# A change to a kernel

A Trainium2 kernel in Tile for eight cores. Each change is traced through the code before it is run; then its result is given, and at the end why.

## The inputs

From the reference program:

~~~python
kernel_name = 'mk_recurrent_d1_jaxref_r8_2ecb94'
~~~

The reference program's inputs, by name, type and shape, before any split over the cores:

~~~text
L0_attn_hidden_states: bfloat16 [8, 512, 256]
L0_attn_q_a_w: bfloat16 [192, 256]
L0_attn_q_a_ln_w: bfloat16 [192]
L0_attn_q_b_w: bfloat16 [3072, 192]
L0_attn_kv_a_w: bfloat16 [128, 256]
L0_attn_kv_a_ln_w: bfloat16 [64]
L0_attn_kv_b_w: bfloat16 [4096, 64]
L0_attn_o_w: bfloat16 [256, 2048]
L0_ffn_w1: bfloat16 [8, 256, 1024]
L0_ffn_b1: bfloat16 [8, 1024]
L0_ffn_w2: bfloat16 [8, 1024, 256]
L0_ffn_b2: bfloat16 [8, 256]
~~~

## The kernel

This version passes the check below. Lines that stand in the diff are not repeated here, as marked.

~~~python
import ml_dtypes
import numpy as np
import concourse.bass as bass
from concourse import mybir
G8 = [list(range(8))]
CORES = ("core_a", "core_b", "hbm")
BF = mybir.dt.bfloat16
FH = mybir.dt.float16
F32 = mybir.dt.float32
ACT = mybir.ActivationFunctionType
ALU = mybir.AluOpType
AX = mybir.AxisListType
NEG = -1.0e30
def input_shard_spec():
    return {
        "L0_attn_hidden_states": (CORES, None, None),
        "L0_attn_q_b_w": (CORES, None),
        "L0_attn_kv_b_w": (CORES, None),
        "L0_attn_o_w": (None, CORES),
        "L0_ffn_w1": (CORES, None, None),
        "L0_ffn_b1": (CORES, None),
        "L0_ffn_w2": (CORES, None, None),
        "L0_ffn_b2": (CORES, None),
    }
def _tables():
    inv = 1.0 / 10000.0 ** (np.arange(0, 64, 2, dtype=np.float64) / 64)
    ang = np.outer(inv, np.arange(512))
    return np.concatenate([np.tile(np.cos(ang), (4, 1)), np.tile(np.sin(ang), (4, 1))], 1).astype(np.float16)
def _merge(*lists):
    keyed = [((k + 0.5) / len(l), i, k, f) for i, l in enumerate(lists) for k, f in enumerate(l)]
    for _, _, _, f in sorted(keyed, key=lambda e: e[:3]):
        f()
def kernel(tc, ins, outs):
    nc = tc.nc
    with (
        tc.sbuf_pool(name="sb", bufs=1) as sb,
        tc.sbuf_pool(name="wk", bufs=2) as wk,
        tc.psum_pool(name="pg", bufs=2) as pg,
        tc.psum_pool(name="pst", bufs=2) as pst,
        tc.psum_pool(name="po", bufs=2) as po,
        tc.manual_schedule(),
    ):
        _body(tc, nc, ins, outs[0], sb, wk, pg, pst, po)
def _body(tc, nc, ins, out, sb, wk, pg, pst, po):
    x = ins["L0_attn_hidden_states"]
    qaw, qln, qbw = ins["L0_attn_q_a_w"], ins["L0_attn_q_a_ln_w"], ins["L0_attn_q_b_w"]
    kvaw, kvln, kvbw = ins["L0_attn_kv_a_w"], ins["L0_attn_kv_a_ln_w"], ins["L0_attn_kv_b_w"]
    ow = ins["L0_attn_o_w"]
    w1, b1, w2, b2 = ins["L0_ffn_w1"], ins["L0_ffn_b1"], ins["L0_ffn_w2"], ins["L0_ffn_b2"]
    V, S, T, P = nc.vector, nc.scalar, nc.tensor, nc.gpsimd
    const = nc.inline_tensor(_tables(), name="consts")
    g_send = nc.dram_tensor("g_send", [8, 64 * 256], BF)
    g_recv = nc.dram_tensor("g_recv", [8, 64 * 256], BF)
    xs = sb.tile([128, 4, 256], BF, name="xs")
    qb_n = sb.tile([128, 2, 192], BF, name="qb_n")
    qb_r = sb.tile([128, 192], BF, name="qb_r")
    kvb = sb.tile([128, 4, 64], BF, name="kvb")
    owt = sb.tile([128, 2, 256], BF, name="owt")
# ... lines 59 to 70 stand in the diff
    nc.scalar.dma_start(out=qb_n[:], in_=qbv[:, 0:128, :].rearrange("h d q -> d h q"))
    nc.sync.dma_start(out=xs[:, 2:4, :], in_=xv[:, 2:4, :])
    nc.scalar.dma_start(out=kvb[:], in_=kvbw.rearrange("(s d) c -> d s c", d=128))
    nc.sync.dma_start(out=qb_r[0:64, :], in_=qbv[0, 128:192, :])
    nc.sync.dma_start(out=qb_r[64:128, :], in_=qbv[1, 128:192, :])
# ... lines 76 to 132 stand in the diff
    pw = pst.tile([128, 2, 512], F32, name="st_w", tag="st_")
    for h in range(2):
# ... lines 135 to 197 stand in the diff
    pkk = pst.tile([128, 2, 512], F32, name="st_k", tag="st_")
    for i in range(2):
        for c in range(2):
            T.matmul(pkk[:, i, :], lhsT=kvT[:, c, 128 * i : 128 * i + 128], rhs=xT[:, :, c, :], start=c == 0, stop=c == 1)
    pqq = pst.tile([128, 2, 512], F32, name="st_qa", tag="st_")
# ... lines 203 to 394 stand in the diff
~~~

## The check

Each version is built for the chip and then run in the instruction-level simulator with its race detector on. The run must end, and the outputs must be finite and agree with the reference within bounds. A version can fail by a data race, a semaphore race, a deadlock, NaN or inf, wrong values, a read of memory that it has not written, or a refusal by the build. The simulator fills memory that was never written with NaN and refuses most reads of bytes that still belong to an earlier tile. Tile gives a tile its slot at its first write; tiles of one tag take their slots in the order in which the code first writes them, while other ready work may be reordered; a deadlock over slots is found when the kernel is built. The race detector takes semaphore waits and drains, with what follows from them, as order. Queue order serves between TensorE's matmuls and transposes, except in the row-tile case below; on another engine it does not order a compute instruction's write after an earlier compute instruction's read, whatever the distance. It also counts as data races, when nothing orders them, two engines on one PSUM bank and 32-partition quadrant, reads included; two matmuls from different row tiles of one tiling mode into one bank and quadrant; and two Pool instructions in which different Q7 cores both read or both write the same 16 partitions, the cores being counted from each operand's start partition. A wait on an engine's compute instruction covers its earlier compute instructions. Most reads of SBUF or PSUM bytes last written under another tensor's name are refused, padding included.

## Change 1, to the kernel above

~~~diff
--- before.py
+++ after.py
@@ -59,12 +59,39 @@
     qa = sb.tile([128, 2, 256], BF, name="qa")
     kva = sb.tile([128, 256], BF, name="kva")
     vec = sb.tile([16, 128], BF, name="vec")
-    b2b = sb.tile([128, 256], BF, name="b2b")
+    b2z = sb.tile([128, 256], BF, name="b2z")
     w1t = sb.tile([128, 2, 1024], BF, name="w1t")
     w2t = sb.tile([128, 8, 256], BF, name="w2t")
     cs = sb.tile([128, 1024], FH, name="cs")
     cos, sin = cs[:, 0:512], cs[:, 512:1024]
+    epsln = sb.tile([128, 1], F32, name="epsln")
+    epsrm = sb.tile([128, 1], F32, name="epsrm")
+    lnsc = sb.tile([128, 1], F32, name="lnsc")
+    identB = sb.tile([128, 128], BF, name="identB")
+    ident = sb.tile([128, 128], FH, name="identH")
+    mask = sb.tile([128, 512], BF, name="mask")
+    row0 = sb.tile([128, 128], BF, name="row0")
+    o192 = sb.tile([128, 2, 128], FH, name="o192")
+    o64 = sb.tile([128, 128], FH, name="o64")
+    EWa = sb.tile([128, 8, 256], FH, name="EWa")
+    EWb = sb.tile([128, 8, 256], FH, name="EWb")
+    EWo = sb.tile([128, 8, 256], FH, name="EWo")
     S.preload_act_table_set("natural_log_exp_and_others")
+    V.memset(identB[:], 1.0)
+    V.memset(b2z[:], 0.0)
+    V.memset(epsln[:], 1e-5)
+    V.memset(epsrm[:], 1e-6)
+    V.memset(lnsc[:], float(-0.5 * np.log(192.0)))
+    V.memset(mask[:], 0.0)
+    V.memset(o192[:], 1.0 / 192)
+    V.memset(o192[64:128, 1, :], 0.0)
+    V.memset(o64[:], 1.0 / 64)
+    V.memset(o64[64:128, :], 0.0)
+    V.memset(row0[:], 0.0)
+    V.memset(row0[0:1, :], 1.0)
+    P.affine_select(identB[:], identB[:], [[-1, 128]], ALU.is_equal, 0.0, base=0, channel_multiplier=1)
+    P.tensor_copy(ident[:], identB[:])
+    P.affine_select(mask[:, 384:512], mask[:, 384:512], [[-1, 128]], ALU.is_ge, NEG, base=0, channel_multiplier=1)
     xv = x[0].rearrange("(t p) f -> p t f", p=128)
     qbv = qbw.rearrange("(h d) q -> h d q", h=2)
     nc.sync.dma_start(out=xs[:, 0:2, :], in_=xv[:, 0:2, :])
@@ -76,57 +103,26 @@
     nc.scalar.dma_start(out=qa[:, 0, :], in_=qaw[0:128, :])
     nc.scalar.dma_start(out=qa[0:64, 1, :], in_=qaw[128:192, :])
     nc.sync.dma_start(out=kva[:], in_=kvaw[:, :])
-    nc.scalar.dma_start(out=owt[:], in_=ow.rearrange("(c p) d -> p c d", p=128))
     nc.sync.dma_start(out=vec[0:8, :], in_=b1[0].rearrange("(a b) -> a b", a=8))
     nc.sync.dma_start(out=vec[8:11, 0:64], in_=qln.rearrange("(a b) -> a b", a=3))
     nc.sync.dma_start(out=vec[11:12, 0:64], in_=kvln[:].unsqueeze(0))
     nc.sync.dma_start(out=cs[:], in_=const[:, :])
     nc.sync.dma_start(out=w1t[:], in_=w1[0].rearrange("(c p) f -> p c f", p=128))
-    nc.sync.dma_start(out=b2b[:], in_=b2[0:1, :].broadcast_to([128, 256]))
+    nc.sync.dma_start(out=b2z[0:1, :], in_=b2[0:1, :])
     nc.sync.dma_start(out=w2t[:], in_=w2[0].rearrange("(c p) f -> p c f", p=128))
-    epsln = sb.tile([128, 1], F32, name="epsln")
-    epsrm = sb.tile([128, 1], F32, name="epsrm")
-    lnsc = sb.tile([128, 1], F32, name="lnsc")
-    identB = sb.tile([128, 128], BF, name="identB")
-    ident = sb.tile([128, 128], FH, name="identH")
-    mask = sb.tile([128, 512], BF, name="mask")
-    triT = sb.tile([128, 128], BF, name="triT")
-    sel = sb.tile([128, 16, 128], FH, name="sel")
-    o192 = sb.tile([128, 2, 128], FH, name="o192")
-    o64 = sb.tile([128, 128], FH, name="o64")
-    EWa = sb.tile([128, 8, 256], FH, name="EWa")
-    EWb = sb.tile([128, 8, 256], FH, name="EWb")
-    EWo = sb.tile([128, 8, 256], FH, name="EWo")
-    V.memset(identB[:], 1.0)
-    P.affine_select(identB[:], identB[:], [[-1, 128]], ALU.is_equal, 0.0, base=0, channel_multiplier=1)
-    V.memset(sel[:], 1.0)
-    P.tensor_copy(ident[:], identB[:])
-    P.affine_select(sel[:], sel[:], [[-1, 16], [0, 128]], ALU.is_equal, 0.0, base=0, channel_multiplier=1)
-    V.memset(epsln[:], 1e-5)
-    V.memset(epsrm[:], 1e-6)
-    V.memset(lnsc[:], float(-0.5 * np.log(192.0)))
-    V.memset(mask[:], 0.0)
-    V.memset(triT[:], 0.0)
-    V.memset(o192[:], 1.0 / 192)
-    V.memset(o192[64:128, 1, :], 0.0)
-    V.memset(o64[:], 1.0 / 64)
-    V.memset(o64[64:128, :], 0.0)
-    V.memset(EWb[64:128, :, :], 0.0)
-    P.affine_select(mask[:, 384:512], mask[:, 384:512], [[-1, 128]], ALU.is_ge, NEG, base=0, channel_multiplier=1)
-    P.affine_select(triT[:], triT[:], [[1, 128]], ALU.is_ge, NEG, base=0, channel_multiplier=-1)
+    nc.sync.dma_start(out=owt[:], in_=ow.rearrange("(c p) d -> p c d", p=128))
     xn = sb.tile([128, 4, 256], FH, name="xn")
     xT = sb.tile([128, 8, 2, 64], FH, name="xT")
     xF = sb.tile([128, 8, 2, 64], FH, name="xF")
     mv = sb.tile([128, 4, 2], F32, name="mv")
     rs = sb.tile([128, 4], F32, name="rs")
+    st = sb.tile([128, 4, 6], F32, name="st")
     for t in range(4):
-        st = wk.tile([128, 6], F32, name="st")
-        V.bn_stats(st[:], xs[:, t, :])
-        V.bn_aggr(mv[:, t, :], st[:])
+        V.bn_stats(st[:, t, :], xs[:, t, :])
+    for t in range(4):
+        V.bn_aggr(mv[:, t, :], st[:, t, :])
     S.activation(rs[:], mv[:, :, 1], ACT.Ln, bias=epsln[:])
     S.activation(rs[:], rs[:], ACT.Exp, scale=-0.5)
-    for t in range(4):
-        V.tensor_scalar(xn[:, t, :], xs[:, t, :], mv[:, t, 0:1], rs[:, t : t + 1], ALU.subtract, ALU.mult)
     WGa = sb.tile([128, 256], FH, name="WGa")
     WGb = sb.tile([64, 256], FH, name="WGb")
     WGo = sb.tile([128, 256], FH, name="WGo")
@@ -135,63 +131,49 @@
         T.matmul(pw[:, 0, 64 * h : 64 * h + 64], lhsT=qb_n[:, h, 0:128], rhs=kvb[:, 2 * h, :], start=True, stop=True)
     for h in range(2):
         T.matmul(pw[0:64, 0, 128 + 64 * h : 192 + 64 * h], lhsT=qb_n[:, h, 128:192], rhs=kvb[:, 2 * h, :], start=True, stop=True)
-    S.copy(WGa[:, 0:128], pw[:, 0, 0:128])
-    S.copy(WGb[:, 0:128], pw[0:64, 0, 128:256])
     pr = pg.tile([128, 1024], BF, name="gb", tag="g")
     T.transpose(pr[:, 0:128], qb_r[:, 0:128], identB[:])
     T.transpose(pr[0:64, 128:256], qb_r[:, 128:192], identB[:])
+    for t in range(4):
+        V.tensor_scalar(xn[:, t, :], xs[:, t, :], mv[:, t, 0:1], rs[:, t : t + 1], ALU.subtract, ALU.mult)
+    S.copy(WGa[:, 0:128], pw[:, 0, 0:128])
+    S.copy(WGb[:, 0:128], pw[0:64, 0, 128:256])
     for dst, src in ((WGa[:, 128:256], pr[:, 0:128]), (WGb[:, 128:256], pr[0:64, 128:256])):
         S.copy(dst.rearrange("p (a h j) -> p h a j", a=2, h=2), src.rearrange("p (h a j) -> p h a j", h=2, a=2))
-    for c in range(2):
-        px = po.tile([128, 1024], FH, name="o_x", tag="o")
-        for t in range(4):
-            T.transpose(px[:, 128 * t : 128 * t + 128], xn[:, t, 128 * c : 128 * c + 128], ident[:])
-        V.tensor_copy(xT[:, :, c, :], px[:, 0:512].rearrange("p (s f) -> p s f", s=8))
-    pt = pg.tile([128, 1024], BF, name="gb2", tag="g")
-    for h in range(2):
-        for c in range(2):
-            T.transpose(pt[:, 256 * h + 128 * c : 256 * h + 128 * c + 128], owt[:, c, 128 * h : 128 * h + 128], identB[:])
-    owT = sb.tile([128, 2, 256], BF, name="owT")
-    S.copy(owT[:].rearrange("p a b -> p (a b)"), pt[:, 0:512])
-    pwo = pst.tile([128, 2, 512], F32, name="st_wo", tag="st_")
-    for h in range(2):
-        T.matmul(pwo[64 * h : 64 * h + 64, 0, 0:256], lhsT=kvb[:, 2 * h + 1, :], rhs=owT[:, h, :], start=True, stop=True)
-    S.activation(WGo[:], pwo[:, 0, 0:256], ACT.Copy, scale=0.5)
-    fold = "p s c f -> p s (c f)"
-    with tc.collective(replica_groups=G8, shared_outs=[EWa[:], EWb[:], EWo[:], xF[:]], sems=3) as cc:
-        r0, r1, r2 = cc.sems
-        gather = "R p f -> S p R f"
-        n0 = cc.remote_dma_broadcast_einops(EWa[:], WGa[:], remote_sem=r0, repeat=gather)
-        n0 += cc.remote_dma_broadcast_einops(EWb[0:64], WGb[:], remote_sem=r0, repeat=gather)
-        n1 = cc.remote_dma_broadcast_einops(xF[:].rearrange(fold), xT[:].rearrange(fold), remote_sem=r1, rearrange="R p S f -> S p R f")
-        n2 = cc.remote_dma_broadcast_einops(EWo[:], WGo[:], remote_sem=r2, repeat=gather)
-        cc.wait_inc(r1, n1, acquire=[xF[:]])
-        cc.wait_inc(r0, n0, acquire=[EWa[:], EWb[:]])
-        cc.wait_inc(r2, n2, acquire=[EWo[:]])
     qaT = sb.tile([128, 2, 256], FH, name="qaT")
     kvT = sb.tile([128, 2, 256], FH, name="kvT")
     pk = pg.tile([128, 1024], BF, name="gb5", tag="g")
     for c in range(2):
         T.transpose(pk[:, 128 * c : 128 * c + 128], kva[:, 128 * c : 128 * c + 128], identB[:])
+    for c in range(2):
+        T.transpose(pk[:, 512 + 192 * c : 512 + 192 * c + 128], qa[:, 0, 128 * c : 128 * c + 128], identB[:])
+        T.transpose(pk[:, 512 + 192 * c + 128 : 512 + 192 * c + 192], qa[0:64, 1, 128 * c : 128 * c + 128], identB[0:64, 0:64])
+    pxs = []
+    for c in range(2):
+        px = po.tile([128, 1024], FH, name="o_x", tag="o")
+        pxs.append(px)
+        for t in range(4):
+            T.transpose(px[:, 128 * t : 128 * t + 128], xn[:, t, 128 * c : 128 * c + 128], ident[:])
+    V.tensor_copy(xT[:, :, 0, :], pxs[0][:, 0:512].rearrange("p (s f) -> p s f", s=8))
+    V.tensor_copy(xT[:, :, 1, :], pxs[1][:, 0:512].rearrange("p (s f) -> p s f", s=8))
     pkv = pk[:, 0:256].rearrange("p (c f) -> p c f", c=2)
     V.tensor_copy(kvT[:, :, 0:128], pkv)
     V.tensor_copy(kvT[:, :, 128:192], pkv[:, :, 0:64])
     V.tensor_scalar(kvT[:, :, 192:224], pkv[:, :, 96:128], -1.0, None, ALU.mult)
     V.tensor_copy(kvT[:, :, 224:256], pkv[:, :, 64:96])
-    pq = pg.tile([128, 1024], BF, name="gb4", tag="g")
-    for c in range(2):
-        T.transpose(pq[:, 192 * c : 192 * c + 128], qa[:, 0, 128 * c : 128 * c + 128], identB[:])
-        T.transpose(pq[:, 192 * c + 128 : 192 * c + 192], qa[0:64, 1, 128 * c : 128 * c + 128], identB[0:64, 0:64])
-    pqv = pq[:, 0:384].rearrange("p (c f) -> p c f", c=2)
+    pqv = pk[:, 512:896].rearrange("p (c f) -> p c f", c=2)
     S.copy(qaT[:, :, 0:192], pqv)
     S.copy(qaT[:, :, 192:256], pqv[:, :, 128:192])
-    pv = pg.tile([128, 512], F32, name="gv", tag="g")
-    T.matmul(pv[:, 0:8], lhsT=vec[0:8, :], rhs=identB[0:8, 0:8], start=True, stop=True)
-    for half, col, src in ((0, 8, 8), (1, 8, 9), (0, 9, 10), (1, 9, 10), (0, 10, 11)):
-        T.matmul(pv[64 * half : 64 * half + 64, col : col + 1], lhsT=vec[0:12, 0:64], rhs=identB[0:12, src : src + 1], start=True, stop=True)
-    vecT = sb.tile([128, 16], F32, name="vecT")
-    V.tensor_copy(vecT[:, 0:10], pv[:, 0:10])
-    V.tensor_copy(vecT[0:64, 10:11], pv[0:64, 10:11])
+    V.memset(EWb[64:128, :, :], 0.0)
+    fold = "p s c f -> p s (c f)"
+    gather = "R p f -> S p R f"
+    with tc.collective(replica_groups=G8, shared_outs=[EWa[:], EWb[:], xF[:]], sems=2) as cc:
+        r0, r1 = cc.sems
+        n0 = cc.remote_dma_broadcast_einops(EWa[:], WGa[:], remote_sem=r0, repeat=gather)
+        n0 += cc.remote_dma_broadcast_einops(EWb[0:64], WGb[:], remote_sem=r0, repeat=gather)
+        n1 = cc.remote_dma_broadcast_einops(xF[:].rearrange(fold), xT[:].rearrange(fold), remote_sem=r1, rearrange="R p S f -> S p R f")
+        cc.wait_inc(r0, n0, acquire=[EWa[:], EWb[:]])
+        cc.wait_inc(r1, n1, acquire=[xF[:]])
     KT = sb.tile([128, 512], FH, name="KT")
     CV = sb.tile([128, 4, 66], FH, name="CV")
     cq = sb.tile([128, 2, 512], FH, name="cq")
@@ -203,192 +185,220 @@
     for a in range(2):
         for c in range(2):
             T.matmul(pqq[:, a, :], lhsT=qaT[:, c, 128 * a : 128 * a + 128], rhs=xT[:, :, c, :], start=c == 0, stop=c == 1)
+    pv = pg.tile([128, 512], F32, name="gv", tag="g")
+    T.matmul(pv[:, 0:8], lhsT=vec[0:8, :], rhs=identB[0:8, 0:8], start=True, stop=True)
+    for half, col, src in ((0, 8, 8), (1, 8, 9), (0, 9, 10), (1, 9, 10), (0, 10, 11)):
+        T.matmul(pv[64 * half : 64 * half + 64, col : col + 1], lhsT=vec[0:12, 0:64], rhs=identB[0:12, src : src + 1], start=True, stop=True)
+    vecT = sb.tile([128, 16], F32, name="vecT")
+    V.tensor_copy(vecT[:, 0:10], pv[:, 0:10])
+    V.tensor_copy(vecT[0:64, 10:11], pv[0:64, 10:11])
+    tk = wk.tile([128, 2, 512], FH, name="tk")
+    V.tensor_tensor(tk[64:128, 0, :], pkk[64:128, 0, :], cos[64:128, :], ALU.mult)
+    V.tensor_tensor(tk[64:128, 1, :], pkk[64:128, 1, :], sin[64:128, :], ALU.mult)
     sqk = wk.tile([128, 512], FH, name="sqk")
     S.activation(sqk[:], pkk[:, 0, :], ACT.Square)
     sqq = wk.tile([128, 2, 512], FH, name="sqq")
     S.activation(sqq[:], pqq[:], ACT.Square)
-    pss = pg.tile([128, 512], F32, name="g7", tag="g")
+    psq = po.tile([128, 512], F32, name="o_q", tag="o")
+    pss = po.tile([128, 512], F32, name="o_k", tag="o")
     T.matmul(pss[:], lhsT=o64[:], rhs=sqk[:], start=True, stop=True)
-    psq = pg.tile([128, 512], F32, name="g9", tag="g")
     for a in range(2):
         T.matmul(psq[:], lhsT=o192[:, a, :], rhs=sqq[:, a, :], start=a == 0, stop=a == 1)
     rk = wk.tile([128, 512], F32, name="rk")
+    rq = wk.tile([128, 512], F32, name="rq")
     S.activation(rk[0:64, :], pss[0:64, :], ACT.Ln, bias=epsrm[0:64])
     S.activation(rk[0:64, :], rk[0:64, :], ACT.Exp, scale=-0.5)
-    rq = wk.tile([128, 512], F32, name="rq")
     S.activation(rq[:], psq[:], ACT.Ln, bias=epsrm[:])
     S.activation(rq[:], rq[:], ACT.Exp, scale=-0.5, bias=lnsc[:])
-    tk = wk.tile([128, 2, 512], FH, name="tk")
-    V.tensor_tensor(tk[64:128, 0, :], pkk[64:128, 0, :], cos[64:128, :], ALU.mult)
-    V.tensor_tensor(tk[64:128, 1, :], pkk[64:128, 1, :], sin[64:128, :], ALU.mult)
     V.tensor_tensor(KT[64:128, :], tk[64:128, 0, :], tk[64:128, 1, :], ALU.add)
     V.scalar_tensor_tensor(KT[0:64, :], pkk[0:64, 0, :], vecT[0:64, 10:11], rk[0:64, :], ALU.mult, ALU.mult)
     for a in range(2):
         V.scalar_tensor_tensor(cq[:, a, :], pqq[:, a, :], vecT[:, 8 + a : 9 + a], rq[:], ALU.mult, ALU.mult)
     V.memset(CV[:, :, 64:66], 1.0)
-    hT = sb.tile([128, 8, 512], BF, name="hT")
-    g2 = sb.tile([128, 4, 256], BF, name="g2")
-    yb = sb.tile([128, 4, 256], BF, name="yb")
-    yt = sb.tile([128, 4, 256], BF, name="yt")
-    for f in range(8):
-        if f % 2 == 0:
-            ph = pst.tile([128, 2, 512], F32, name="st_h", tag="st_")
-        for c in range(2):
-            T.matmul(ph[:, f % 2, :], lhsT=w1t[:, c, 128 * f : 128 * f + 128], rhs=xF[:, :, c, :], start=c == 0, stop=c == 1)
-        S.activation(hT[:, f, :], ph[:, f % 2, :], ACT.Gelu, bias=vecT[:, f : f + 1])
-    pcv = pg.tile([128, 4, 64], FH, name="gb8", tag="g")
-    for j in range(4):
-        T.transpose(pcv[:, j, :], KT[0:64, 128 * j : 128 * j + 128], ident[0:64, 0:64])
-    V.tensor_copy(CV[:, :, 0:64], pcv[:])
-    pf = pst.tile([128, 2, 512], F32, name="st_b", tag="st_")
-    for i in range(4):
-        pfi = pf[:, i // 2, 256 * (i % 2) : 256 * (i % 2) + 256]
-        for f in range(8):
-            T.matmul(pfi, lhsT=hT[:, f, 128 * i : 128 * i + 128], rhs=w2t[:, f, :], start=f == 0, stop=f == 7)
-        V.tensor_tensor(yb[:, i, :], pfi, b2b[:], ALU.add)
-    S.activation(yt[:], yb[:], ACT.Tanh, scale=0.5)
-    V.scalar_tensor_tensor(g2[:], yt[:], 1.0, yb[:], ALU.add, ALU.mult)
-    nc.sync.dma_start(out=g_send[:, :].rearrange("(b s) (c f) -> (s c) b f", s=2, c=64), in_=g2[:])
-    with tc.collective(replica_groups=G8, shared_outs=[g_recv[:, :]], sems=1) as cc:
-        (r,) = cc.sems
-        n = cc.remote_dma_broadcast_einops(
-            g_recv[:, :].rearrange("s c -> (s c)"), g_send[:, :].rearrange("s c -> (s c)"),
-            remote_sem=r, rearrange="R (S c) -> S (R c)")
-        cc.wait_inc(r, n, acquire=[g_recv[:, :]])
-    gg = sb.tile([128, 4, 256], BF, name="gg")
-    Q = sb.tile([128, 16, 512], FH, name="Q")
     EWx = sb.tile([128, 2, 2, 8, 64], FH, name="EWx")
     for a, E in enumerate((EWa, EWb)):
         V.tensor_copy(EWx[:, a].rearrange("p k r f -> p r k f"), E[:, :, 128:256].rearrange("p r (k f) -> p r k f", k=2))
+    def values():
+        pcv = pg.tile([128, 4, 64], FH, name="gb8", tag="g")
+        for j in range(4):
+            T.transpose(pcv[:, j, :], KT[0:64, 128 * j : 128 * j + 128], ident[0:64, 0:64])
+        V.tensor_copy(CV[:, :, 0:64], pcv[:])
+    owT = sb.tile([128, 2, 256], BF, name="owT")
+    def out_weights():
+        pt = pg.tile([128, 1024], BF, name="gb2", tag="g")
+        for h in range(2):
+            for c in range(2):
+                T.transpose(pt[:, 256 * h + 128 * c : 256 * h + 128 * c + 128], owt[:, c, 128 * h : 128 * h + 128], identB[:])
+        V.tensor_copy(owT[:].rearrange("p a b -> p (a b)"), pt[:, 0:512])
+    def out_weights2():
+        pwo = pg.tile([128, 512], F32, name="gwo", tag="g")
+        for h in range(2):
+            T.matmul(pwo[64 * h : 64 * h + 64, 0:256], lhsT=kvb[:, 2 * h + 1, :], rhs=owT[:, h, :], start=True, stop=True)
+        V.tensor_scalar(WGo[:], pwo[:, 0:256], 0.5, None, ALU.mult)
+        with tc.collective(replica_groups=G8, shared_outs=[EWo[:]], sems=1) as cc:
+            (r,) = cc.sems
+            n = cc.remote_dma_broadcast_einops(EWo[:], WGo[:], remote_sem=r, repeat=gather)
+            cc.wait_inc(r, n, acquire=[EWo[:]])
+    hT = sb.tile([128, 8, 512], BF, name="hT")
+    g2 = sb.tile([128, 4, 256], BF, name="g2")
+    yt = sb.tile([128, 4, 256], BF, name="yt")
+    gg = sb.tile([128, 4, 256], BF, name="gg")
+    def ffn1(f):
+        def go():
+            ph = pg.tile([128, 512], F32, name="g_h", tag="g")
+            for c in range(2):
+                T.matmul(ph[:], lhsT=w1t[:, c, 128 * f : 128 * f + 128], rhs=xF[:, :, c, :], start=c == 0, stop=c == 1)
+            S.activation(hT[:, f, :], ph[:], ACT.Gelu, bias=vecT[:, f : f + 1])
+        return go
+    def ffn2(k):
+        def go():
+            pf = po.tile([128, 512], F32, name="o_f", tag="o")
+            for i in range(2):
+                pfi = pf[:, 256 * i : 256 * i + 256]
+                T.matmul(pfi, lhsT=row0[:], rhs=b2z[:], start=True, stop=False)
+                for f in range(8):
+                    T.matmul(pfi, lhsT=hT[:, f, 256 * k + 128 * i : 256 * k + 128 * i + 128], rhs=w2t[:, f, :], start=False, stop=f == 7)
+            yk = yt[:, 2 * k : 2 * k + 2, :].rearrange("p a b -> p (a b)")
+            S.activation(yk, pf[:], ACT.Tanh, scale=0.5)
+            V.scalar_tensor_tensor(g2[:, 2 * k : 2 * k + 2, :].rearrange("p a b -> p (a b)"), yk, 1.0, pf[:], ALU.add, ALU.mult)
+        return go
+    def send_gate():
+        nc.sync.dma_start(out=g_send[:, :].rearrange("(b s) (c f) -> (s c) b f", s=2, c=64), in_=g2[:])
+        with tc.collective(replica_groups=G8, shared_outs=[g_recv[:, :]], sems=1) as cc:
+            (r,) = cc.sems
+            n = cc.remote_dma_broadcast_einops(
+                g_recv[:, :].rearrange("s c -> (s c)"), g_send[:, :].rearrange("s c -> (s c)"),
+                remote_sem=r, rearrange="R (S c) -> S (R c)")
+            cc.wait_inc(r, n, acquire=[g_recv[:, :]])
+    Q = sb.tile([128, 16, 512], FH, name="Q")
+    ropes = [sb.tile([128, 2, 2, 512], FH, name="ropes%d" % k) for k in range(2)]
     def project(dst, w):
         for a in range(2):
             T.matmul(dst, lhsT=w(a), rhs=cq[:, a, :], start=a == 0, stop=a == 1)
-    def queries(G):
-        pab = pst.tile([128, 2, 512], F32, name="st_q", tag="st_")
-        for k in range(2):
-            project(pab[:, k, :], lambda a: EWx[:, a, k, 2 * G : 2 * G + 2, :].rearrange("p r f -> p (r f)"))
-        ab = wk.tile([128, 2, 512], FH, name="ab")
-        S.copy(ab[:], pab[:])
-        pn = pst.tile([128, 2, 512], F32, name="st_n", tag="st_")
-        for k in range(2):
-            project(pn[:, k, :], lambda a: (EWa, EWb)[a][:, 2 * G + k, 0:128])
-        tt = wk.tile([128, 4, 512], FH, name="tt")
-        o12 = wk.tile([128, 2, 512], FH, name="o12")
-        V.tensor_tensor(tt[:, 0:2, :], ab[:], cos.unsqueeze(1).broadcast_to([128, 2, 512]), ALU.mult)
-        V.tensor_tensor(tt[:, 2:4, :], ab[:], sin.unsqueeze(1).broadcast_to([128, 2, 512]), ALU.mult)
-        V.tensor_tensor(o12[:, 0, :], tt[:, 0, :], tt[:, 3, :], ALU.subtract)
-        V.tensor_tensor(o12[:, 1, :], tt[:, 1, :], tt[:, 2, :], ALU.add)
-        for hh in range(4):
+    def rope(G):
+        def go():
+            pab = pst.tile([128, 2, 512], F32, name="st_q", tag="st_")
             for k in range(2):
-                nc.sync.dma_start(out=Q[64 + 32 * k : 96 + 32 * k, 4 * G + hh, :], in_=o12[32 * hh : 32 * hh + 32, k, :])
-        Qv = Q[:, 4 * G : 4 * G + 4, :].rearrange("p (r h) q -> p r h q", h=2)
-        S.copy(Qv[0:64, :, 0, :], pn[0:64, :, :])
-        V.tensor_copy(Qv[0:64, :, 1, :], pn[64:128, :, :])
-    ms, mTs, PTs, OTs = {}, {}, {}, {}
-    def f_max(u, h):
-        t, g = u
+                project(pab[:, k, :], lambda a: EWx[:, a, k, 2 * G : 2 * G + 2, :].rearrange("p r f -> p (r f)"))
+            ab = wk.tile([128, 2, 512], FH, name="ab")
+            S.copy(ab[:], pab[:])
+            tt = wk.tile([128, 4, 512], FH, name="tt")
+            o12 = ropes[G // 2][:, :, G % 2, :]
+            V.tensor_tensor(tt[:, 0:2, :], ab[:], cos.unsqueeze(1).broadcast_to([128, 2, 512]), ALU.mult)
+            V.tensor_tensor(tt[:, 2:4, :], ab[:], sin.unsqueeze(1).broadcast_to([128, 2, 512]), ALU.mult)
+            V.tensor_tensor(o12[:, 0, :], tt[:, 0, :], tt[:, 3, :], ALU.subtract)
+            V.tensor_tensor(o12[:, 1, :], tt[:, 1, :], tt[:, 2, :], ALU.add)
+        return go
+    def place(k2):
+        def go():
+            Qg = Q[:].rearrange("p (g h) q -> p g h q", h=4)
+            for hh in range(4):
+                for k in range(2):
+                    nc.sync.dma_start(out=Qg[64 + 32 * k : 96 + 32 * k, 2 * k2 : 2 * k2 + 2, hh, :], in_=ropes[k2][32 * hh : 32 * hh + 32, k, :, :])
+        return go
+    def nope(G):
+        def go():
+            pn = pst.tile([128, 2, 512], F32, name="st_n", tag="st_")
+            for k in range(2):
+                project(pn[:, k, :], lambda a: (EWa, EWb)[a][:, 2 * G + k, 0:128])
+            Qv = Q[:, 4 * G : 4 * G + 4, :].rearrange("p (r h) q -> p r h q", h=2)
+            S.copy(Qv[0:64, :, 0, :], pn[0:64, :, :])
+            V.tensor_copy(Qv[0:64, :, 1, :], pn[64:128, :, :])
+        return go
+    items = [(t, p) for t in (3, 2, 1, 0) for p in range(8)]
+    sc, pr_, pts, os_ = {}, {}, {}, {}
+    def s_max(n):
+        t, p = items[n]
         kn = 128 * (t + 1)
-        def go():
-            if h == 0:
-                m = ms[u] = wk.tile([128, 128], F32, name="m")
-                V.memset(m[:], 0.0)
-            m = ms[u]
-            H = 8 * g + h
-            pS = pg.tile([128, 512], F32, name="g11", tag="g")
-            T.matmul(pS[:, 0:kn], lhsT=Q[:, H, 128 * t : 128 * t + 128], rhs=KT[:, 0:kn], start=True, stop=True)
-            junk = wk.tile([128, 512], BF, name="junk")
-            V.tensor_tensor_reduce(junk[:, 0:kn], pS[:, 0:kn], mask[:, 512 - kn : 512], 1.0, -3.0e38, ALU.add, ALU.max, m[:, H : H + 1])
-        return go
-    def f_mt(u):
-        def go():
-            nm = wk.tile([128, 128], FH, name="nm")
-            V.tensor_scalar(nm[:], ms[u][:], -1.0, None, ALU.mult)
-            pm = po.tile([128, 1024], FH, name="o5", tag="o")
-            T.transpose(pm[:, 0:128], nm[:], ident[:])
-            mT = mTs[u] = wk.tile([128, 128], FH, name="mT")
-            V.tensor_copy(mT[:], pm[:, 0:128])
-        return go
-    def f_exp(u, j):
-        t, g = u
-        st = {}
-        def bank(b):
-            def go():
-                if b == 0:
-                    st["p"] = pst.tile([128, 2, 512], F32, name="st_s", tag="st_")
-                if j == t and b == 0:
-                    PTs[u] = wk.tile([128, 4, 8, 128], FH, name="PT")
-                pT = st["p"]
-                h0 = 8 * g + 4 * b
-                T.matmul(pT[:, b, :], lhsT=KT[:, 128 * j : 128 * j + 128], rhs=Q[:, h0 : h0 + 4, 128 * t : 128 * t + 128], start=True, stop=False)
-                if j == t:
-                    T.matmul(pT[:, b, :], lhsT=identB[:], rhs=triT[:].unsqueeze(1).broadcast_to([128, 4, 128]), start=False, stop=False)
-                for h in range(4):
-                    T.matmul(pT[:, b, 128 * h : 128 * h + 128], lhsT=sel[:, h0 + h, :], rhs=mTs[u][:], start=False, stop=h == 3)
-                if b == 1:
-                    S.activation(PTs[u][:, j, :, :].rearrange("p h q -> p (h q)"), pT[:].rearrange("p b q -> p (b q)"), ACT.Exp)
-            return go
-        return [bank(0), bank(1)]
-    def f_pv(u, g4):
-        t, g = u
-        st = {}
-        def part(k):
-            def go():
-                if g4 == 0 and k == 0:
-                    st_ = OTs.setdefault(u, {})
-                    st_["O"] = wk.tile([128, 8, 64], FH, name="O")
-                    st_["rc"] = wk.tile([128, 8], F32, name="rc")
-                if k == 0:
-                    st["p"] = po.tile([128, 4, 66], F32, name="o6", tag="o")
-                pO = st["p"]
-                for h in (2 * k, 2 * k + 1):
-                    for j in range(t + 1):
-                        T.matmul(pO[:, h, :], lhsT=PTs[u][:, j, 4 * g4 + h, :], rhs=CV[:, j, :], start=j == 0, stop=j == t)
-                if k == 1:
-                    O, rc = OTs[u]["O"], OTs[u]["rc"]
-                    hs = slice(4 * g4, 4 * g4 + 4)
-                    V.reciprocal(rc[:, hs], pO[:, :, 64])
-                    V.tensor_tensor(O[:, hs, :], pO[:, :, 0:64], rc[:, hs].unsqueeze(2).broadcast_to([128, 4, 64]), ALU.mult)
-            return go
-        return [part(0), part(1)]
-    def f_ot(u):
-        def go():
-            O = OTs[u]["O"]
-            OT = OTs[u]["OT"] = wk.tile([128, 4, 128], FH, name="OT", bufs=3)
-            pOT = po.tile([128, 8, 128], FH, name="o7", tag="o")
-            for r in range(4):
-                T.transpose(pOT[:, r, :], O[:, 2 * r : 2 * r + 2, :].rearrange("p a c -> p (a c)"), ident[:])
-            V.tensor_copy(OT[:], pOT[:, 0:4, :])
-        return go
-    def f_y(t):
-        def go():
-            pY = po.tile([128, 512], F32, name="o8", tag="o")
-            for r in range(8):
-                T.matmul(pY[:, 0:256], lhsT=OTs[t, r // 4]["OT"][:, r % 4, :], rhs=EWo[:, r, :], start=r == 0, stop=r == 7)
-            ys = wk.tile([128, 256], F32, name="ys")
-            yo = sb.tile([128, 256], BF, name="yo%d" % t)
-            V.tensor_tensor(ys[:], pY[:, 0:256], gg[:, t, :], ALU.mult)
-            V.tensor_tensor(yo[:], ys[:], xs[:, t, :], ALU.add)
-            ya = sb.tile([128, 8, 256], BF, name="ya%d" % t)
-            with tc.collective(replica_groups=G8, shared_outs=[ya[:]], sems=1) as cc:
-                (r_,) = cc.sems
-                n = cc.remote_dma_broadcast_einops(ya[:], yo[:], remote_sem=r_, repeat="R p f -> S p R f")
-                cc.wait_inc(r_, n, acquire=[ya[:]])
-            nc.sync.dma_start(out=out[:, 128 * t : 128 * t + 128, :].rearrange("b p f -> p b f"), in_=ya[:])
-        return go
-    units = [(t, g) for t in (3, 2, 1, 0) for g in range(2)]
-    def maxes(u):
-        return [f_max(u, h) for h in range(8)] + [f_mt(u)]
-    for G in range(4):
-        queries(G)
+        pS = pst.tile([128, 2, 512], F32, name="st_s", tag="st_")
+        neg = wk.tile([128, 2, 512], F32, name="neg", bufs=3)
+        nm = wk.tile([128, 2], F32, name="nm", bufs=3)
+        sc[n] = (neg, nm)
+        for i in range(2):
+            T.matmul(pS[:, i, 0:kn], lhsT=Q[:, 2 * p + i, 128 * t : 128 * t + 128], rhs=KT[:, 0:kn], start=True, stop=True)
+        for i in range(2):
+            V.tensor_tensor_reduce(neg[:, i, 0:kn], pS[:, i, 0:kn], mask[:, 512 - kn : 512], -1.0, 3.0e38, ALU.add, ALU.min, nm[:, i : i + 1])
+    def s_exp(n):
+        t, p = items[n]
+        kn = 128 * (t + 1)
+        neg, nm = sc.pop(n)
+        pp = pr_[n] = wk.tile([128, 2, 512], FH, name="pp", bufs=3)
+        for i in range(2):
+            S.activation(pp[:, i, 0:kn], neg[:, i, 0:kn], ACT.Exp, scale=-1.0, bias=nm[:, i : i + 1])
+    def s_tr(n):
+        t, p = items[n]
+        pp = pr_.pop(n)
+        w = 128 * (t + 1)
+        ptp = pg.tile([128, 1024], FH, name="g_t", tag="g")
+        for i in range(2):
+            for j in range(t + 1):
+                T.transpose(ptp[:, i * w + 128 * j : i * w + 128 * j + 128], pp[:, i, 128 * j : 128 * j + 128], ident[:])
+        pt_ = pts[n] = wk.tile([128, 1024], FH, name="pt_", bufs=3)
+        if n % 3 == 2:
+            S.copy(pt_[:, 0 : 2 * w], ptp[:, 0 : 2 * w])
+        else:
+            V.tensor_copy(pt_[:, 0 : 2 * w], ptp[:, 0 : 2 * w])
+    def s_pv(n):
+        t, p = items[n]
+        w = 128 * (t + 1)
+        pt_ = pts.pop(n)
+        if p % 2 == 0:
+            os_["p"] = po.tile([128, 4, 66], F32, name="o6", tag="o")
+        if p % 4 == 0:
+            os_[t, p // 4] = wk.tile([128, 8, 64], FH, name="O")
+            os_["rc"] = wk.tile([128, 8], F32, name="rc")
+        pO, O, rc = os_["p"], os_[t, p // 4], os_["rc"]
+        for i in range(2):
+            for j in range(t + 1):
+                T.matmul(pO[:, 2 * (p % 2) + i, :], lhsT=pt_[:, i * w + 128 * j : i * w + 128 * j + 128], rhs=CV[:, j, :], start=j == 0, stop=j == t)
+        if p % 2 == 1:
+            hs = slice(4 * (p // 2 % 2), 4 * (p // 2 % 2) + 4)
+            V.reciprocal(rc[:, hs], pO[:, :, 64])
+            V.tensor_tensor(O[:, hs, :], pO[:, :, 0:64], rc[:, hs].unsqueeze(2).broadcast_to([128, 4, 64]), ALU.mult)
+    def s_out(n):
+        t, p = items[n]
+        if p % 4 != 3:
+            return
+        half = p // 4
+        O = os_[t, half]
+        OT = os_["OT%d" % half] = wk.tile([128, 4, 128], FH, name="OT", bufs=3)
+        pOT = po.tile([128, 8, 128], FH, name="o7", tag="o")
+        for r in range(4):
+            T.transpose(pOT[:, r, :], O[:, 2 * r : 2 * r + 2, :].rearrange("p a c -> p (a c)"), ident[:])
+        S.copy(OT[:], pOT[:, 0:4, :])
+        if half == 0:
+            return
+        pY = po.tile([128, 512], F32, name="o8", tag="o")
+        for r in range(8):
+            T.matmul(pY[:, 0:256], lhsT=os_["OT%d" % (r // 4)][:, r % 4, :], rhs=EWo[:, r, :], start=r == 0, stop=r == 7)
+        ys = wk.tile([128, 256], F32, name="ys")
+        yo = sb.tile([128, 256], BF, name="yo%d" % t)
+        V.tensor_tensor(ys[:], pY[:, 0:256], gg[:, t, :], ALU.mult)
+        V.tensor_tensor(yo[:], ys[:], xs[:, t, :], ALU.add)
+        ya = sb.tile([128, 8, 256], BF, name="ya%d" % t)
+        with tc.collective(replica_groups=G8, shared_outs=[ya[:]], sems=1) as cc:
+            (r_,) = cc.sems
+            n_ = cc.remote_dma_broadcast_einops(ya[:], yo[:], remote_sem=r_, repeat=gather)
+            cc.wait_inc(r_, n_, acquire=[ya[:]])
+        nc.sync.dma_start(out=out[:, 128 * t : 128 * t + 128, :].rearrange("b p f -> p b f"), in_=ya[:])
+    ffn1(0)()
+    ffn1(1)()
+    values()
+    out_weights()
+    _merge([ffn1(f) for f in range(2, 8)], [rope(0), rope(1), place(0), nope(0), nope(1)])
+    out_weights2()
+    _merge([ffn2(0), ffn2(1)], [rope(2), rope(3), place(1), nope(2), nope(3)])
+    send_gate()
     nc.sync.dma_start(out=gg[:], in_=g_recv[:, :].rearrange("(t s) (c f) -> (s c) t f", s=2, c=64))
-    _merge(maxes(units[0]))
-    for i in range(len(units) + 1):
-        a = maxes(units[i + 1]) if i + 1 < len(units) else []
-        b = [f for j in range(units[i][0], -1, -1) for f in f_exp(units[i], j)] if i < len(units) else []
-        c = []
-        if i >= 1:
-            u = units[i - 1]
-            c = f_pv(u, 0) + f_pv(u, 1) + [f_ot(u)]
-            if u[1] == 1:
-                c.append(f_y(u[0]))
-        _merge(b, c, a)
+    N = len(items)
+    for n in range(N + 5):
+        if n < N:
+            s_max(n)
+        if 2 <= n < N + 2:
+            s_tr(n - 2)
+        if 1 <= n < N + 1:
+            s_exp(n - 1)
+        if 3 <= n < N + 3:
+            s_pv(n - 3)
+        if 4 <= n < N + 4:
+            s_out(n - 4)
~~~

### Trace

1. Hunks in order.
   - Constants and memsets move to the front. `b2b` becomes `b2z`, `row0` is new, and `triT` and `sel` go.
   - `owt` moves to the sync queue, and `b2z[0:1, :]` takes the bias row.
   - `st` becomes one `[128, 4, 6]` tile, and the `xn` writes move later.
   - The `qa` transposes move into `pk`, both `px` tiles are filled before their copies, and EWo leaves the first collective (now two semaphores).
   - `pss` and `psq` move to tag "o". The FFN, query and output-weight work become closures, the query work and most of the FFN's under `_merge`.
   - `ropes` replaces `o12`. Softmax goes from a transposed-score form to a row form using `neg`, `nm`, `pp`, `ptp`, `pt_`, in a five-stage loop.

2. Constants. `V.memset(identB[:], 1.0)` precedes the Pool select, then `P.tensor_copy(ident[:], identB[:])`. All Pool operands start at partition 0, so each Q7 core meets only its own 16 partitions. `mask` is zeroed, then its last 128 columns keep p - k >= 0, which is causal for query p and key k. No reader of `triT`, `sel` or `b2b` remains in the new lines.

3. Is the bias matmul sound? `b2z` is zero except row 0, and `row0` is zero except row 0, which is one. So `lhsT=row0[:], rhs=b2z[:]` gives b2[n] on all 128 rows. The DMA into `b2z[0:1, :]` comes after the memset as a tracked overwrite, and all 128 partitions are written.

4. In ffn2, `pf` holds two groups in one bank. Group i=0 issues start=True, then eight matmuls with start=False; only then does i=1 issue its start=True. The Trainium skill's PSUM page says `first_mm` clears bits over the whole bank but not data, so i=0, already complete, keeps its sum. The read is Tanh on ScalarE, then VectorE with `yk` as input, so the two readers are ordered by data. VectorE has one PSUM input there. The value (tanh(y/2)+1)·y with the 0.5 in WGo is the same gate as before.

5. `pk` columns: kva takes 0..255. For c=0 qa takes 512..639 and 640..703; for c=1, 704..831 and 832..895. The view 512:896 split as 2×192 matches. VectorE reads kva's part while ScalarE reads qa's part of one bank. Could these collide? They are accesses to one tile, and Tile serializes any same-bank pair of two engines within a tensor. The same closes VectorE's `tk` reads beside ScalarE's Square on `pkk`.

6. PSUM space: pg 2 banks, pst 2×2, po 2, total 8. Early tag order for "g" is `pr`, `pk`, `pv`, with `pv` taking `pr`'s slot after the ScalarE copies. For "st_" it is `pw`, `pkk`, `pqq`, with `pw` released by the WGa and WGb copies. For "o" it is both `px` tiles, then `pss`, `psq`, then `pf`. Each wait is on a reader written earlier, needing nothing later.

7. Collectives. EWb rows 64..127 are zeroed by `V.memset(EWb[64:128, :, :], 0.0)` before the collective, and the broadcast writes only `EWb[0:64]`. Every later full-partition read of EWb, by EWx and `nope`, therefore meets written bytes. r0 and r1 each have their own count and acquire. EWo has its own collective, issued after WGo is written from `pwo`; its acquire precedes the `pY` matmuls. Each semaphore has one kind of increment and one wait.

8. `pwo` uses partition halves 0..63 and 64..127, that is different quadrants, so two starts do not disturb each other. `owT` is written by `out_weights` before `out_weights2`.

9. Query placement. rope(G) writes `ropes[G // 2][:, :, G % 2, :]`: G=0 to tile 0 slot 0, G=1 to tile 0 slot 1, G=3 to tile 1 slot 1. place(0) moves [32, 2, 512] from partitions 32hh, half k, into Q groups 0 and 1, head hh, partitions 64+32k; place(1) fills groups 2 and 3. `_merge` keeps each list's order, so both ropes precede their place. Q rows 0..63 come from nope: head 2r+h, as before. All 16 heads are written.

10. Softmax arithmetic. `tensor_tensor_reduce` with -1.0, 3.0e38, add, min yields neg = -(s+mask) and nm = min(neg) = -max(s+mask). This reads the scale as applied to the sum before the reduction; the removed call used scale 1.0, and the Trainium skill does not say. Under that reading exp(-neg + nm) = exp(s - max), at most 1. Masked entries hold 1e30, finite in F32, and give exp of about -1e30 = 0. `CV` columns 64 and 65 are one, so pO column 64 is the row sum, at least 1.

11. Pipeline by hand. Loop 0: s_max(0). Loop 1: s_max(1), s_exp(0). Loop 2: s_max(2), s_tr(0), s_exp(1). Loop 3 adds s_pv(0), loop 4 s_out(0). `neg`, `nm`, `pp` and `pt_` have three buffers and each is read one loop after its write. `ptp` for t=3 spans 2·512 = 1024 FH columns, exactly one bank; for t=1, w=256 covers 512 and the copy reads only `0 : 2 * w`. The last useful loop is 35, where s_out(31) runs.

12. Tag "o" in that loop is the tightest place. Take loop 11: s_pv(8) is item t=2, p=0 and opens a new pO (slot Y), left open until item 9. Then s_out(7), p=7, half 1, writes `pOT`, then `pY`. pOT takes X, the slot of the pO of items 6 and 7, whose last readers are the reciprocal and multiply of loop 10. Then pY needs a slot. Y cannot be released before loop 12's matmuls, which follow pY on TensorE. Does this lock? Only if slots must go strictly in turn. Tile allocates from a free pool, and X returns when `S.copy(OT[:], pOT[:, 0:4, :])` ends. That copy precedes pY and needs only pOT, so pY takes X.
    In the half==0 case only pO and pOT are live. For t=0, p=7, no new pO is open.

13. Cross-engine order in loop 11: the ScalarE copy waits on pOT's transposes, which wait on VectorE's loop-10 multiply. pY's VectorE multiply then waits on TensorE, EWo and `gg`. `gg` depends on send_gate, issued before the loop. Nothing waits on a later instruction.

14. Other tiles: `O` has two buffers and its new first write comes at odd p, after the older half's transposes. `OT` has three and both halves are live for pY. `os_["rc"]` is renewed at p=0 and 4, before use. SBUF is roughly 100 KiB in sb plus some 60 KiB in wk, against about 208 usable.

15. Weighing: no line yields an unordered access, an unwritten read or a changed value. The riskiest access is pY's first write while a pO stays open. It is closed by `S.copy(OT[:], pOT[:, 0:4, :])` freeing a slot from the pool; the leftover risk is a strictly rotating slot choice, which would be a build-time deadlock. A pass is the forecast.

Verdict before the run: it passes the check (chance of passing: 77 in 100).

### Result

The version passed the check.

## Why change 1 passed

A near version produced NaN or inf:

~~~text
concourse.bass_interp.WorkerFailure: Worker process crashed during simulation: 1 (exit code 1), 2 (exit code 1), 3 (exit code 1), 4 (exit code 1), 5 (exit code 1), 6 (exit code 1), 7 (exit code 1), 8 (exit code 1)
Worker 1 raised bass_rust.NonfiniteError: o7_685 has 65536 nan elements, 100%
(The other workers' errors are in this exception's `raised`, and on stderr.)
~~~

From that version to this one:

~~~diff
--- before.py
+++ after.py
@@ -346,7 +346,7 @@
             os_["p"] = po.tile([128, 4, 66], F32, name="o6", tag="o")
         if p % 4 == 0:
-            os_["O"] = wk.tile([128, 8, 64], FH, name="O")
+            os_[t, p // 4] = wk.tile([128, 8, 64], FH, name="O")
             os_["rc"] = wk.tile([128, 8], F32, name="rc")
-        pO, O, rc = os_["p"], os_["O"], os_["rc"]
+        pO, O, rc = os_["p"], os_[t, p // 4], os_["rc"]
         for i in range(2):
             for j in range(t + 1):
@@ -361,5 +361,5 @@
             return
         half = p // 4
-        O = os_["O"]
+        O = os_[t, half]
         OT = os_["OT%d" % half] = wk.tile([128, 4, 128], FH, name="OT", bufs=3)
         pOT = po.tile([128, 8, 128], FH, name="o7", tag="o")
~~~

The place where the near version broke is the handle of `O` between `s_pv` and `s_out`. In each trip `s_pv(n - 3)` runs before `s_out(n - 4)`. In trip 7, `s_pv(4)` has t=3, p=4, so `p % 4 == 0` creates the second half's `O`; then `s_out(3)` must transpose the first half's. `os_[t, p // 4]` keeps both, and `O = os_[t, half]` fetches (3, 0).

In the near version `os_["O"]` was one entry. `s_pv(4)` overwrote it, so `s_out(3)` took the new tile, whose first write comes only with `s_pv(5)` in trip 8. The four transposes therefore read unwritten memory, which the check's text says holds NaN. The message fits: tile name `o7`, and 4 × 128 × 128 = 65536 elements, all NaN. It does not print the trip; trip 7 is the first where this occurs, so likely that one.

The deciding rule is in the code: a dictionary entry read one stage later, after a newer one may have been made, must have a key that the newer one does not overwrite, here `t, p // 4`. Slots are safe too: wk gives `O` two, and trip 8's first write follows trip 7's transposes in code order.

On a chip. No chip run of this version is shown, and a pass in the simulator leaves that open.

The trace in hindsight. Steps 11 and 14 came nearest: the first laid out the one-trip lag, the second noted that the new `O` is first written "at odd p, after the older half's transposes". That is correct for slots, but no step asked which tile `s_out` looks up once `s_pv` has made a new one, so the near version's risk was left unclosed. Step 15 ranked `pY`'s slot highest instead; the pass settles that doubt, since no deadlock was found at build. Step 10 openly guessed that the -1.0 scales the sum before the reduction; the pass agrees with that reading.

To carry over. When a loop is split into lagged stages sharing Python dictionary entries, run one trip where the producer starts a new group just before the consumer finishes the old one, and check that the key still names the old tile.
